# A change to a kernel

A Trainium2 kernel in raw Bass. Each change is traced through the code before it is run; then its result is given, and at the end why.

## The inputs

From the reference program:

~~~python
kernel_name = 'mk_adaln_d2_jaxref_r8_42ce68'
~~~

The reference program's inputs, by name, type and shape:

~~~text
L0_attn_x: float32 [2, 1024, 128]
L0_attn_W_rvk: float32 [384, 128]
L0_attn_W_out: float32 [128, 128]
L0_attn_time_decay: float32 [128]
L0_attn_time_first: float32 [128]
L0_ffn_Wr: float32 [128, 8]
L0_ffn_br: float32 [8]
L0_ffn_W1: float32 [8, 128, 512]
L0_ffn_b1: float32 [8, 512]
L0_ffn_W2: float32 [8, 512, 128]
L0_ffn_b2: float32 [8, 128]
L0_c: float32 [2, 128]
L0_wmod: float32 [128, 768]
L1_attn_time_maa_x: float32 [1, 1, 128]
L1_attn_time_maa_w: float32 [1, 1, 128]
L1_attn_time_maa_k: float32 [1, 1, 128]
L1_attn_time_maa_v: float32 [1, 1, 128]
L1_attn_time_maa_r: float32 [1, 1, 128]
L1_attn_time_maa_g: float32 [1, 1, 128]
L1_attn_maa_w1: float32 [128, 160]
L1_attn_maa_w2: float32 [5, 32, 128]
L1_attn_time_decay: float32 [1, 1, 128]
L1_attn_td_w1: float32 [128, 64]
L1_attn_td_w2: float32 [64, 128]
L1_attn_u: float32 [16, 8]
L1_attn_Wr: float32 [128, 128]
L1_attn_Wk: float32 [128, 128]
L1_attn_Wv: float32 [128, 128]
L1_attn_Wg: float32 [128, 128]
L1_attn_Wo: float32 [128, 128]
L1_attn_ln_g: float32 [128]
L1_attn_ln_b: float32 [128]
L1_ffn_W1: float32 [8, 512, 128]
L1_ffn_W2: float32 [8, 128, 512]
L1_ffn_Wr: float32 [8, 128]
L1_c: float32 [2, 128]
L1_wmod: float32 [128, 768]
~~~

## The kernel

This version passes the check below. Parts that the changes do not touch are left out, as marked.

~~~python
from contextlib import ExitStack
import numpy as np
import concourse.bass as bass
from concourse import mybir
F32 = mybir.dt.float32
F32R = mybir.dt.float32r
I32 = mybir.dt.int32
ALU = mybir.AluOpType
ACT = mybir.ActivationFunctionType
AX_X = mybir.AxisListType.X
P = 128
NB = 2
T = 1024
N = NB * T
BLK = 512
NBLK = N // BLK
BPB = T // BLK
NT = T // P
NE = 8
FH = 512
NC = FH // P
HALVES = 2 * NB
TOPK = 2
NQ = (TOPK * T + NE * (P - 1)) // P
# ... lines 25 to 27 left out
XG, WR, YR, HID = 8, 6, 8, 2
# ... lines 29 to 31 left out
HK = 8
EMIX = 32
EDEC = 64
LN_EPS = 1e-5
# ... lines 36 to 43 left out
NCOL = 16
MIXES = ("w", "k", "v", "r", "g")
SLOTS = BPB * HK
KVR_PAIR = ((0, 1, 3), (2, 0, 1))
TABLE = ("gelu_and_others", "silu_and_others")
EXP = ("natural_log_exp_and_others", "exp_and_others")
LOG = "natural_log_exp_and_others"
TANH = ("exp_and_others", "gelu_and_others", "silu_and_others", "sigmoid_and_others")
# ... lines 52 to 74 stand in the diff
    for _ in parts:
        pass
def merged(order, **streams):
    for parts in streams.values():
        next(parts, None)
    for item in order.split():
        for _ in range(int(item[1:] or 1)):
# ... lines 82 to 95 left out
def program(nc, x_d, wrvk_d, wout0_d, cols_d, wmod_d, wp_d, b1_d, b2_d, br_d, wr_d,
# ... lines 97 to 99 left out
    with ExitStack() as ctx:
        def sb(name, shape, dt=F32):
            return ctx.enter_context(nc.sbuf_tensor(name, shape, dt))
        def sem(name):
            return ctx.enter_context(nc.semaphore(name))
        x = sb("x", [P, N])
        H = sb("H", [P, NB, T + 1])
        w_ring = sb("w_ring", [P, WR, 2 * FH])
        xg = sb("xg", [P, XG, P])
        xs = sb("xs", [P, 2, GRP * P])
        hid = sb("hid", [P, HID, NC * P])
        ys = sb("ys", [P, YR, P])
        htok = sb("htok", [P, NT, P])
        v_hi = sb("v_hi", [P, T], F32R)
        v_lo = sb("v_lo", [P, T], F32R)
        sel = sb("sel", [P, HK, P], F32R)
# ... lines 116 to 122 stand in the diff
        cond = sb("cond", [P, 2 * NB])
        one_c = sb("one_c", [P, 2, 2, NB])
        gate = sb("gate", [P, 2, 2, NB])
        wdec = sb("wdec", [P, 1])
        b1 = sb("b1", [P, NE * NC])
        b2 = sb("b2", [P, P])
        br = sb("br", [P, NE])
        wr = sb("wr", [P, 2, NE])
        maaw1 = sb("maaw1", [P, 5 * EMIX])
        maaw2 = sb("maaw2", [P, P])
        maaw2g = sb("maaw2g", [EMIX, P])
        tdw1 = sb("tdw1", [P, EDEC])
        tdw2 = sb("tdw2", [EDEC, P])
        wproj = sb("wproj", [P, 5, P])
        consts = sb("consts", [P, 11, P])
        ident = consts[:, 9, :]
# ... lines 139 to 147 stand in the diff
        earlier = sb("earlier", [P, P])
        tile0 = sb("tile0", [P, NE * NT])
        fills = sb("fills", [P, NT])
        row1 = sb("row1", [P, TOPK * NT])
        small = sb("small", [P, 12, NT])
        sm3 = sb("sm3", [P, 5, NT, NE])
        taken = sb("taken", [P, 3, NE, NT])
# ... lines 155 to 175 left out
        at = [0]
        def blk(ap, i):
            return ap[:, i * BLK:(i + 1) * BLK]
        def view(width):
            a = arena[:, at[0]:at[0] + width]
            at[0] += width
            return a
        xc, sq = [None] * NB, [None] * NB
        xc[0], sq[0], xc[1], sq[1] = view(T), view(T), view(T), view(T)
        ln_end = at[0]
# ... lines 186 to 189 left out
        sel_raw = A0[1]["bb"][:, 0:HK * P].rearrange("p (j n) -> p j n", n=P)
        at[0] = ln_end
# ... lines 192 to 195 left out
        A1.append(A1[0] | {"G": xc[1]})
        y0, xx = [view(T), sq[1]], [view(T), late["xx"]]
        mixA, mixB, td1 = [view(T), late["mixA"]], [view(T), late["mixB"]], [view(T), late["td1"]]
        xf = [[view(T), view(T)], [late["xf0"], late["xf1"]]]
        yy = [xx[0], xf[0][1]]
        kv = [blk(mixA[0], i) for i in range(2)]
        prod = [blk(mixB[0], 0), blk(mixB[0], 1), blk(td1[0], 0)]
        S = [view(BLK + 1), view(BLK + 1)]
        PP = ctx.enter_context(nc.psum_tensor("PP", [P, 8, BLK], F32))
        def per_batch(name):
            return [sem(f"{name}{b}") for b in range(NB)]
        s_x = [sem(f"x_loaded{i}") for i in range(NBLK)]
# ... lines 208 to 213 stand in the diff
        s_mean, s_xc, s_sq = per_batch("ln_mean"), per_batch("ln_centred"), per_batch("ln_squared")
        s_var, s_dg, s_rs = per_batch("ln_var"), per_batch("ln_inverse_on_diagonal"), per_batch("ln_inverse_spread")
        s_h = per_batch("ln_h")
        s_xup = per_batch("x_updated")
        s_kvr = per_batch("attn0_products")
        s_ev0 = list(zip(per_batch("attn0_k_evacuated"), per_batch("attn0_v_evacuated"), per_batch("attn0_r_evacuated")))
        s_pp, s_arg = per_batch("attn0_running_max"), per_batch("attn0_exp_args")
# ... lines 221 to 224 left out
        s_logit, s_lev, s_lexp = sem("logits"), sem("logits_shifted"), sem("logits_exp")
        s_hps, s_htok, s_hrow = sem("h_turned"), sem("h_turned_copied"), sem("h_rows_stored")
        s_taken, s_rank, s_expert = sem("experts_taken"), sem("ranks_counted"), sem("block_experts")
        s_inrow, s_inv, s_idx = sem("slots_spread"), sem("slots_inverted"), sem("slot_indices")
        s_less, s_src = sem("second_less_first"), sem("slot_sources")
        s_b1q, s_b2q = sem("block_bias1"), sem("block_bias2")
        s_w = [sem(f"expert_loaded{p}") for p in range(WR)]
        s_xg = [sem(f"rows_gathered{p}") for p in range(XG)]
        s_xt, s_xs = sem("rows_turned"), sem("rows_turned_copied")
        s_p1, s_hid, s_p2, s_ys = sem("first_products"), sem("hidden"), sem("second_products"), sem("rows_weighted")
        s_sc = [sem(f"rows_scattered{p}") for p in range(YR)]
        s_yt = [sem(f"rows_of_tokens{k}") for k in range(BPB)]
        s_sum, s_fin = sem("token_sums"), sem("token_sums_turned")
        s_mx, s_mxa, s_mxd = sem("attn1_proj_products"), sem("attn1_act_read"), sem("attn1_dve_read")
        s_xmx, s_xf = sem("attn1_mixed_input"), sem("attn1_mix_ready")
        s_wexp, s_dec, s_G = sem("attn1_decay_rate"), sem("attn1_decay"), sem("attn1_output_gate")
        s_ruk, s_q, s_y0 = sem("attn1_ruk"), sem("attn1_q"), sem("attn1_y0")
# ... lines 242 to 248 stand in the diff
            return H[:, b, 1 + o:1 + o + BLK]
        def ln_bank(l, b, i):
            return PP[:, 4 + i if (l, b) == (0, 1) else 5 - i if (l, b) == (2, 1) else 6 + i, :]
        def side(i):
            return PP[:, 6 + i, :]
        def spread_bank(j):
            return PP[:, 5 if j % 2 else 6, :]
        def sums(h, k):
            return side(k) if h >= NB else turn if h else rest
# ... lines 258 to 268 left out
        NACT = sum(r == "act" for _, r in JOBS)
        NDVE = len(JOBS) - NACT
        def read_count(b, idx, i):
            who = JOBS[idx][1]
            before = sum(r == who for _, r in JOBS[:idx])
            jobs = NACT if who == "act" else NDVE
            return (s_mxa if who == "act" else s_mxd), BPB * (jobs * b + before) + i + 1
        def job(name):
            return [n for n, _ in JOBS].index(name)
# ... lines 278 to 282 left out
        def _(sp):
            sp.dma_start(cols[:], cols_d).then_inc(s_cols, 16)
            for i in range(BPB):
                sp.dma_start(blk(x, i), blk(x_d, i)).then_inc(s_x[i], 16)
            sp.dma_start(consts[:, HK:, :], const_d[:, 2 * HK:, :]).then_inc(s_const, 16)
            sp.dma_start(H[:, 0, 1:1 + 6 * P], wmod_d[:, 0, :]).then_inc(s_mod_in[0], 16)
            sp.dma_start(wrvk[:], wrvk_d).then_inc(s_a0w, 16)
            for i in range(BPB, NBLK):
                sp.dma_start(blk(x, i), blk(x_d, i)).then_inc(s_x[i], 16)
            sp.dma_start(H[:, 1, 1:1 + 6 * P], wmod_d[:, 1, :]).then_inc(s_mod_in[1], 16)
            sp.dma_start(wout0[:], wout0_d).then_inc(s_a0w, 16)
# ... lines 294 to 300 stand in the diff
            sp.dma_start(maaw1[:], maaw1_d).then_inc(s_a1w, 16)
            sp.dma_start(maaw2[:], maaw2_d[0:P, :]).then_inc(s_a1w, 16)
            sp.dma_start(maaw2g[:], maaw2_d[P:P + EMIX, :]).then_inc(s_a1w, 16)
            sp.dma_start(tdw1[:], tdw1_d).then_inc(s_a1w, 16)
            sp.dma_start(tdw2[:], tdw2_d).then_inc(s_a1w, 16)
            sp.dma_start(wproj[:], wproj_d).then_inc(s_a1w, 16)
            def load_w(h, q):
                n = NQ * h + q
                if n >= WR:
                    sp.wait_ge(s_p2, n - WR + 1)
                e = sp.value_load(expert[0:1, h % 2, q:q + 1], min_val=0, max_val=2 * NE - 1)
                sp.dma_start(w_ring[:, n % WR, :], wp_d[bass.ds(e, 1)].rearrange("o p n -> p (o n)")).then_inc(s_w[n % WR], 16)
# ... lines 313 to 318 stand in the diff
                    sp.wait_ge(s_sc[p], 16 * ((NQ * (h + 1) - 1 - p) // YR + 1))
                if h:
                    sp.wait_ge(s_fin, BPB * h)
                rows = y_rows[h].rearrange("(r t p) n -> p r t n", r=TOPK, p=P)
                for k in range(BPB):
                    part = slice(4 * k, 4 * k + 4)
                    for r in range(TOPK):
                        sp.dma_start(yt[:, r, part, :], rows[:, r, part, :]).then_inc(s_yt[k], 16)
# ... lines 327 to 331 left out
                    first_w(h + 1)
                rows_of_tokens(h)
                if h in (1, 2):
                    first_w(h + 1)
            for i in range(NBLK):
                sp.wait_ge(s_xup[i // BPB], 3 * BPB + i % BPB + 1)
                sp.dma_start(blk(out_d, i), blk(x, i)).then_inc(s_done, 16)
# ... lines 339 to 355 stand in the diff
                n = NQ * h + q
                if q == 0:
                    pool.wait_ge(s_src, h + 1)
                    pool.wait_ge(s_hrow, 16 * (h + 1))
                if n >= XG:
                    pool.wait_ge(s_xt, n - XG + 1)
# ... lines 362 to 380 left out
            merged(ORDER["POOL"], g=gathers(), s=scatters())
        @block.scalar
        def _(act):
# ... lines 384 to 388 left out
            act.wait_ge(s_cols, 16)
            table(TABLE[1])
            act.activation(cond[:], cols[:, C_COND:C_COND + 2 * NB], ACT.Silu).then_inc(s_silu, 1)
            table(*EXP)
            act.activation(wdec[:], cols[:, C_TD0:C_TD0 + 1], ACT.Exp).then_inc(s_silu, 1)
            def layer_norm(l, b):
# ... lines 395 to 402 stand in the diff
                    act.wait_ge(s_kvr[b], n + 1)
                    act.activation(A["KVR"[n]], pair(KVR_PAIR[b][n]), func).then_inc(s_ev0[b][n], 1)
                yield
                leave(0)
                yield
                leave(1)
# ... lines 409 to 425 left out
            def route(h):
                for k in range(2):
# ... lines 428 to 432 left out
                    act.activation(htok[:, 4 * k:4 * k + 4, :].rearrange("p t n -> p (t n)"), rest, ACT.Copy).then_inc(s_htok, 1)
# ... lines 434 to 441 left out
            def turned(h, g):
                n = NG * h + g
                last = in_group(g)[-1]
                act.wait_ge(s_xt, NQ * h + last + 1)
# ... lines 446 to 449 left out
                act.activation(xs[:, n % 2, 0:width], turn[:, 0:width], ACT.Copy).then_inc(s_xs, 1)
# ... lines 451 to 468 left out
            def weighted(h, q):
# ... lines 470 to 475 left out
                act.activation(ys[:, n % YR, :], PP[:, 2 + n % 2, 0:P], ACT.Copy,
# ... lines 477 to 492 left out
            def decay(b):
                for i in range(BPB):
                    at = blk(A1[b]["dec"], i)
                    act.wait_ge(*read_count(b, job("td2"), i))
                    table(*EXP)
                    act.activation(at, at, ACT.Exp, bias=cols[:, C_TD1:C_TD1 + 1]).then_inc(s_wexp, 1)
                for i in range(BPB):
                    at = blk(A1[b]["dec"], i)
                    act.wait_ge(s_wexp, BPB * b + i + 1)
                    act.activation(at, at, ACT.Exp, scale=-1.0).then_inc(s_dec, 1)
            def attn1_proj(b):
                for idx, (name, reader) in enumerate(JOBS):
                    if reader != "act":
                        continue
                    for i in range(BPB):
# ... lines 508 to 518 left out
                        elif name == "td2":
                            act.activation(blk(A1[b]["dec"], i), src, ACT.Copy).then_inc(s_mxa, 1)
                        elif name == "g":
                            act.activation(blk(A1[b]["G"], i), src, ACT.Copy).then_inc(s_mxa, 1)
                        else:
                            act.activation(blk(A1[b][name.upper()], i), src, ACT.Copy).then_inc(s_mxa, 1)
                    if name == "td2":
                        yield
                        decay(b)
            def output_gate(b):
                yield
                for i in range(BPB):
                    act.wait_ge(*read_count(b, job("g"), i))
                    table(TABLE[1])
                    act.activation(blk(A1[b]["G"], i), blk(A1[b]["G"], i), ACT.Silu).then_inc(s_G, 1)
# ... lines 534 to 541 stand in the diff
                yield from layer_norm(1, b)
                yield from route(b)
                yield from layer_norm(2, b)
                yield from attn1_proj(b)
                yield from output_gate(b)
                yield from group_norm(b)
                yield from layer_norm(3, b)
# ... lines 549 to 551 left out
        def _(pe):
            def modulation():
                for l in range(2):
# ... lines 555 to 557 left out
                    for j in range(6):
                        last = pe.matmul(mod_ps(l)[:, j * NB:(j + 1) * NB], H[:, l, 1 + j * P:1 + (j + 1) * P],
                                         cond[:, l * NB:(l + 1) * NB], start=True, stop=True)
                    last.then_inc(s_modps, 1)
            def layer_norm(l, b):
                k0 = BPB * l
                yield
                if (l, b) == (2, 0):
                    pe.wait_ge(s_h[1], 2 * BPB)
                    pe.wait_ge(s_a1w, 16 * 6)
                if (l, b) == (2, 1):
                    pe.wait_ge(s_hid, NC * NB * NQ)
                    pe.wait_ge(s_ys, NB * NQ)
                    pe.wait_ge(s_xup[0], 3 * BPB)
# ... lines 572 to 592 stand in the diff
                    if n == 0:
                        pe.wait_ge(s_a0w, 16)
                        pe.wait_ge(s_modc, 1)
                        pe.wait_ge(s_h[b], BPB)
                    if n == 1 and b == 0:
                        pe.wait_ge(s_modc, 2)
                    if b and n:
                        pe.wait_ge(s_ev0[0][n - 1], 1)
                    for i in range(BPB):
                        last = pe.matmul(PP[:, 2 * KVR_PAIR[b][n] + i, :], wrvk[:, at0:at0 + P],
                                         h_blk(BPB * b + i), start=True, stop=True)
                    last.then_inc(s_kvr[b], 1)
            def attn0_out(b):
# ... lines 606 to 610 left out
                else:
                    pe.wait_ge(s_h[0], 2 * BPB)
                for i in range(BPB):
                    pe.matmul(side(i), wout0[:], blk(A0[b]["p"], i), start=True, stop=True).then_inc(s_out0[b], 1)
            def route(h):
                F, b = h // NB, h % NB
                yield
# ... lines 618 to 624 stand in the diff
                    pe.wait_ge(s_idx, 1)
                if h == NB:
                    pe.wait_ge(s_h[1], 3 * BPB)
                if h == NB + 1:
                    pe.wait_ge(s_idx, h)
                for n in range(NT):
                    last = pe.matmul(rest[:, n * NE:(n + 1) * NE], H[:, b, 1 + n * P:1 + (n + 1) * P], wr[:, F, :],
                                     start=True, stop=True)
                last.then_inc(s_logit, 1)
                for k in range(2):
# ... lines 635 to 639 left out
                    for n in range(4):
                        at = 1 + (4 * k + n) * P
                        last = pe.transpose(rest[:, n * P:(n + 1) * P], H[:, b, at:at + P], ident)
                    last.then_inc(s_hps, 1)
# ... lines 644 to 647 left out
                pe.matmul(rest[:, 0:NE * NT], ones[:], taken[:, 2].rearrange("p e t -> p (e t)"), start=False, stop=True)
                pe.matmul(rest[:, NE * NT:NE * NT + NE], ones[:], taken[:, 1, :, NT - 1], start=True, stop=True,
                          skip_group_check=True).then_inc(s_rank, 1)
                for k in range(2):
                    yield
                    pe.wait_ge(s_inrow, 2 * h + k + 1)
                    for n in range(NT):
                        i = NT * k + n
                        last = pe.matmul(rest[:, 0:2 * NQ], inrow[b][:, i, :], inblk[:, i].rearrange("p a q -> p (a q)"),
                                         start=(i == 0), stop=(i == TOPK * NT - 1))
                last.then_inc(s_inv, 1)
            def turned(h, g):
# ... lines 660 to 662 left out
                for q in in_group(g):
# ... lines 664 to 666 left out
                    pe.transpose(turn[:, o:o + P], xg[:, m % XG, :], ident).then_inc(s_xt, 1)
            def stage1(h, q):
# ... lines 669 to 675 left out
                for c in range(NC):
                    last = pe.matmul(PP[:, n % 2, c * P:(c + 1) * P], w_ring[:, n % WR, c * P:(c + 1) * P],
                                     xs[:, g % 2, o:o + P], start=True, stop=True)
                last.then_inc(s_p1, 1)
            def stage2(h, q):
# ... lines 681 to 684 left out
                if h < NB:
                    if q == 0:
                        pe.wait_ge(s_b2q, h + 1)
                    pe.matmul(ps, b2q[:, h % 2, q:q + 1].broadcast_to([P, P]), b2[:], start=True, stop=False)
                for c in range(NC):
                    pe.wait_ge(s_hid, NC * n + c + 1)
                    last = pe.matmul(ps, hid[:, n % HID, c * P:(c + 1) * P], w_ring[:, n % WR, FH + c * P:FH + (c + 1) * P],
                                     start=(c == 0 and h >= NB), stop=(c == NC - 1))
                last.then_inc(s_p2, 1)
# ... lines 694 to 716 left out
            def finish(h):
                b = h % NB
                for k in range(BPB):
# ... lines 720 to 731 left out
                    for n in range(BLK // P):
                        last = pe.transpose(sums(h, k)[:, n * P:(n + 1) * P], yt[:, 0, 4 * k + n, :], ident)
                    last.then_inc(s_fin, 1)
            def attn1_proj(b):
                for idx, (name, reader) in enumerate(JOBS):
                    for i in range(BPB):
# ... lines 738 to 744 left out
                        if name in ("mixA", "mixB"):
                            pe.wait_ge(s_xmx, BPB * b + i + 1)
                            lhs, rows = (maaw1[:, 0:P], P) if name == "mixA" else (maaw1[:, P:5 * EMIX], EMIX)
                            src = y0[b]
# ... lines 749 to 767 left out
            def attn1_state(b):
                def bonus(i):
                    pe.wait_ge(s_ruk, BPB * b + i + 1)
                    if i:
                        pe.wait_ge(s_kv, SLOTS * b + HK * i)
                    pe.matmul(side(0), headones, blk(yy[b], i), start=True, stop=True).then_inc(s_q, 1)
                def spread(i, j):
                    n = SLOTS * b + HK * i + j
# ... lines 776 to 782 left out
                def gather(i, j):
                    n = SLOTS * b + HK * i + j
                    pe.wait_ge(s_prod, n + 1)
                    if i and j == 0:
                        pe.wait_ge(s_y, BPB * b + i)
                    pe.matmul(side(1), consts[:, j, :], prod[n % 3], start=(j == 0), stop=(j == HK - 1),
                              skip_group_check=True).then_inc(s_yps, 1)
                def inputs(i):
                    yield (ST_BLOCK * i)
                    bonus(i)
                    for j in range(HK):
                        yield (ST_BLOCK * i + ST_SPREAD + j)
                        spread(i, j)
                def sums(i):
                    for j in range(HK):
# ... lines 798 to 801 left out
                pe.wait_ge(s_mxd, BPB * NDVE * (b + 1))
                if b:
                    pe.wait_ge(s_idx, 3)
                yield from woven(chained(inputs(i) for i in range(BPB)), chained(sums(i) for i in range(BPB)))
            def group_norm(b):
                heads = P // HK
                yield
# ... lines 809 to 821 stand in the diff
                    pe.wait_ge(s_ge, BPB * b + i + 1)
                    for n in range(BLK // P):
                        last = pe.matmul(side(i)[:, n * P:(n + 1) * P], blk(yy[b], i)[:, n * P:(n + 1) * P], ident,
                                         start=True, stop=True)
                    last.then_inc(s_gr, 1)
                yield
                for i in range(BPB):
                    pe.wait_ge(s_yn, BPB * b + i + 1)
                    pe.matmul(side(i), wproj[:, 4, :], blk(y0[b], i), start=True, stop=True).then_inc(s_out1, 1)
# ... lines 831 to 845 left out
            merged(ORDER["PE"], a=batch(0), b=batch(1), m=modulation(), t=all_turned(), f=all_first(), s=all_second(),
                   e=finish(NB))
        @block.vector
        def _(dve):
            chain = [0]
            def link(ins):
                chain[0] += 1
                ins.then_inc(s_chain, 1)
                dve.wait_ge(s_chain, chain[0])
            def col(c):
                return cols[:, c:c + 1]
            def modulation():
                for l in range(2):
# ... lines 859 to 866 left out
                        dve.tensor_scalar(wdec[:], wdec[:], -1.0, None, ALU.mult).then_inc(s_mod, 1)
                    yield
                    link(dve.tensor_scalar(gate_sgn[:, l], ga, 0.0, 2.0, ALU.is_ge, ALU.mult))
                    link(dve.tensor_scalar(gate_sgn[:, l], gate_sgn[:, l], -1.0, None, ALU.add))
                    link(dve.tensor_tensor(gate_abs[:, l], gate_sgn[:, l], ga, ALU.mult))
                    link(dve.scalar_tensor_tensor(gate[:, l], gate_abs[:, l], GATE_FLOOR, gate_sgn[:, l], ALU.max,
# ... lines 873 to 921 stand in the diff
                prev = A["pp"][:, 0:T]
                dve.wait_ge(s_ev0[b][0], 1)
                dve.tensor_tensor_scan(A["pp"][:, 1:T + 1], wdec[:, 0:1].broadcast_to([P, T]), A["K"], NEG_BIG,
                                       ALU.add, ALU.max).then_inc(s_pp[b], 1)
                yield
                dve.wait_ge(s_pp[b], 1)
                dve.scalar_tensor_tensor(A["dE1"], prev, wdec[:, 0:1], A["pp"][:, 1:T + 1], ALU.add,
                                         ALU.subtract).then_inc(s_arg[b], 1)
                yield
                dve.tensor_tensor(A["dE2"], A["K"], A["pp"][:, 1:T + 1], ALU.subtract).then_inc(s_arg[b], 1)
# ... lines 932 to 935 left out
                dve.scalar_tensor_tensor(A["d2"], A["K"], col(C_U0), A["p"], ALU.add, ALU.subtract).then_inc(s_arg[b], 1)
                yield
                dve.tensor_tensor(A["d1"], prev, A["p"], ALU.subtract).then_inc(s_arg[b], 1)
# ... lines 939 to 979 left out
            def attn0_add(b):
                yield
                for i in range(BPB):
                    k = BPB * b + i
                    dve.wait_ge(s_out0[b], i + 1)
                    dve.scalar_tensor_tensor(blk(x, k), side(i), gate[:, 0, 0, b:b + 1], blk(x, k),
                                             ALU.mult, ALU.add).then_inc(s_xup[b], 1)
            def over_experts(k):
                return small[:, k, :].unsqueeze(2).broadcast_to([P, NT, NE])
            def route(h):
# ... lines 990 to 993 left out
                if F == 0:
                    dve.wait_ge(s_small, 16 * 4)
                    dve.tensor_tensor(sm3[:, 0], logits, br[:].unsqueeze(1).broadcast_to([P, NT, NE]), ALU.add).then_inc(s_lev, 1)
# ... lines 997 to 999 left out
                dve.wait_ge(s_const, 16)
                def pick(k, onehot):
                    link(dve.tensor_reduce(small[:, k, :], sm3[:, 0], AX_X, ALU.max))
                    link(dve.tensor_tensor(sm3[:, 2], sm3[:, 0], over_experts(k), ALU.is_equal))
                    link(dve.tensor_tensor(sm3[:, 2], sm3[:, 2], ranks, ALU.mult))
                    link(dve.tensor_reduce(small[:, k + 1, :], sm3[:, 2], AX_X, ALU.max))
                    link(dve.tensor_tensor(sm3[:, onehot], sm3[:, 2], over_experts(k + 1), ALU.is_equal))
# ... lines 1007 to 1012 left out
                dve.tensor_tensor(flat[2], flat[1], flat[0], ALU.subtract).then_inc(s_taken, 1)
                dve.tensor_tensor(small[:, 7, :], small[:, 5, :], small[:, 3, :], ALU.subtract).then_inc(s_less, 1)
# ... lines 1015 to 1017 left out
                link(dve.tensor_tensor(full[:], count.unsqueeze(2).broadcast_to([P, NE, NT]),
                                       fills[:].unsqueeze(1).broadcast_to([P, NE, NT]), ALU.is_gt))
                link(dve.tensor_reduce(blocks[:, 0, :], full[:], AX_X, ALU.add))
                link(dve.tensor_tensor_scan(blocks[:, 1, :], ones[:, 0:NE], blocks[:, 0, :], 0.0, ALU.mult, ALU.add))
                link(dve.tensor_tensor(blocks[:, 2, :], blocks[:, 1, :], blocks[:, 0, :], ALU.subtract))
                link(dve.scalar_tensor_tensor(place[:], blocks[:, 2, :].unsqueeze(2).broadcast_to([P, NE, NT]), float(P),
                                              rest[:, 0:NE * NT].rearrange("p (e t) -> p e t", t=NT), ALU.mult, ALU.add))
                link(dve.tensor_tensor(mine[:], sm3[:, 3:5],
                                       place[:].rearrange("p e t -> p t e").unsqueeze(1).broadcast_to([P, TOPK, NT, NE]), ALU.mult))
                link(dve.tensor_reduce(spot[:, 0].rearrange("p (k t) -> p k t", k=TOPK), mine[:], AX_X, ALU.add))
                link(dve.tensor_scalar(spot[:, 2], spot[:, 0], 0.5 - P / 2, P * ROUND, ALU.add, ALU.add))
                link(dve.scalar_tensor_tensor(spot[:, 3], spot[:, 2], P * ROUND, spot[:, 0], ALU.subtract, ALU.subtract))
                yield
                half = TOPK * NT // 2
                dve.tensor_tensor(ohq[:], blockat[:].unsqueeze(1).broadcast_to([P, TOPK * NT, NQ]),
                                  spot[:, 2].unsqueeze(2).broadcast_to([P, TOPK * NT, NQ]), ALU.is_equal)
# ... lines 1034 to 1037 left out
                dve.tensor_tensor(inblk[:, :, 0, :], ohq[:], row1[:].unsqueeze(2).broadcast_to([P, TOPK * NT, NQ]), ALU.mult)
                gates = small[:, 9:9 + TOPK, :].rearrange("p k t -> p (k t)")
                dve.tensor_tensor(inblk[:, :, 1, :], ohq[:], gates.unsqueeze(2).broadcast_to([P, TOPK * NT, NQ]), ALU.mult)
                dve.tensor_tensor(inrow[b][:, 0:half], upneg[:].unsqueeze(1).broadcast_to([P, half, P]),
                                  spot[:, 3, 0:half].unsqueeze(2).broadcast_to([P, half, P]), ALU.is_equal).then_inc(s_inrow, 1)
                dve.tensor_tensor(inrow[b][:, half:], upneg[:].unsqueeze(1).broadcast_to([P, half, P]),
                                  spot[:, 3, half:].unsqueeze(2).broadcast_to([P, half, P]), ALU.is_equal).then_inc(s_inrow, 1)
                yield
                link(dve.tensor_tensor(over[:], blocks[:, 1, :].unsqueeze(1).broadcast_to([P, NQ, NE]),
                                       upto[:, 0:NQ].unsqueeze(2).broadcast_to([P, NQ, NE]), ALU.is_le))
# ... lines 1048 to 1051 left out
                if F == 0:
                    yield
                    dve.wait_ge(s_small, 16 * 4)
                    dve.tensor_scalar(b2q[:, p, :], who[:, 1, :], pidx[:, 0:1], None, ALU.is_equal).then_inc(s_b2q, 1)
                    dve.wait_ge(s_hrow, 16 * (h + 1))
                    link(dve.tensor_tensor(over[:], upto[:, 0:NE].unsqueeze(1).broadcast_to([P, NQ, NE]),
                                           who[:, 1, :].unsqueeze(2).broadcast_to([P, NQ, NE]), ALU.is_equal))
                    link(dve.tensor_tensor(b1x, over[:].unsqueeze(2).broadcast_to([P, NQ, NC, NE]),
                                           b1[:].rearrange("p (e c) -> p c e", c=NC).unsqueeze(1).broadcast_to([P, NQ, NC, NE]),
# ... lines 1061 to 1066 left out
                link(dve.tensor_scalar(skip[:], rest[:, 0:NQ], 0.0, NOWHERE, ALU.is_equal, ALU.mult))
                dve.tensor_copy(slot_gate[:, p, :], rest[:, NQ:2 * NQ])
                dve.scalar_tensor_tensor(dest[:, p, :], rest[:, 0:NQ], -1.0, skip[:], ALU.add, ALU.add).then_inc(s_idx, 1)
            def finish(h):
# ... lines 1071 to 1076 left out
                for k in range(BPB):
                    yield
                    dve.wait_ge(s_fin, BPB * h + k + 1)
                    at = blk(x, BPB * b + k)
                    dve.scalar_tensor_tensor(at, sums(h, k), gate[:, F, 1, b:b + 1], at, ALU.mult, ALU.add).then_inc(s_xup[b], 1)
            def attn1_proj(b):
                for i in range(BPB):
                    yield
                    h = h_blk(BPB * b + i)
                    hprev = H[:, b, i * BLK:(i + 1) * BLK]
                    dve.wait_ge(s_h[b], BPB * 3)
                    link(dve.tensor_tensor(blk(xx[b], i), hprev, h, ALU.subtract))
                    dve.scalar_tensor_tensor(blk(y0[b], i), blk(xx[b], i), col(C_MAA), h, ALU.mult, ALU.add).then_inc(s_xmx, 1)
                users = [job(n) for n in ("td1", "k", "v", "r", "g")]
                f = 0
                for idx, (name, reader) in enumerate(JOBS):
                    if reader != "dve":
                        continue
                    for i in range(BPB):
                        yield
                        at = blk(xf[b][f % 2], i)
# ... lines 1098 to 1100 left out
                        dve.scalar_tensor_tensor(at, job_bank(b, idx, i), col(C_MAA + 1 + f), blk(xx[b], i), ALU.add,
                                                 ALU.mult).then_inc(s_mxd, 1)
                        dve.wait_ge(*read_count(b, idx, i))
                        dve.tensor_tensor(at, at, h_blk(BPB * b + i), ALU.add).then_inc(s_xf, 1)
                    f += 1
            def attn1_state(b):
                A = A1[b]
                def outer(i, j):
                    n = SLOTS * b + HK * i + j
# ... lines 1110 to 1113 left out
                def state(i, j):
                    n = SLOTS * b + HK * i + j
# ... lines 1116 to 1124 left out
                    dve.tensor_tensor_scan(S[n % 2][:, 1:BLK + 1], blk(A["dec"], i), kv[n % 2], start, ALU.mult,
                                           ALU.add).then_inc(s_S, 1)
                    if i == 0:
                        dve.wait_ge(s_S, n + 1)
                        link(dve.tensor_copy(carry[:, j:j + 1], S[n % 2][:, BLK:BLK + 1]))
                    dve.wait_ge(s_S, n + 1)
                    dve.tensor_tensor(prod[n % 3], blk(A["R"], i), S[n % 2][:, 0:BLK], ALU.mult).then_inc(s_prod, 1)
                def bonus(i):
                    dve.wait_ge(s_q, BPB * b + i + 1)
                    dve.tensor_tensor(blk(y0[b], i), blk(A["V"], i), side(0), ALU.mult).then_inc(s_y0, 1)
                def take(i):
                    dve.wait_ge(s_yps, SLOTS * b + HK * (i + 1))
                    dve.wait_ge(s_y0, BPB * b + i + 1)
                    dve.tensor_tensor(blk(yy[b], i), blk(y0[b], i), side(1), ALU.add).then_inc(s_y, 1)
                def states(i):
                    yield (ST_BLOCK * i + 2)
                    bonus(i)
                    for j in range(HK + 1):
                        yield (ST_BLOCK * i + ST_OUTER + j)
                        if j < HK:
# ... lines 1145 to 1155 left out
                for i in range(BPB):
                    dve.scalar_tensor_tensor(blk(yy[b], i), blk(A["R"], i), col(C_U1), blk(A["K"], i), ALU.mult,
# ... lines 1158 to 1161 left out
                for k in range(2):
                    link(dve.memset(S[k][:, 0:1], 0.0))
                dve.tensor_copy(v_hi[:], A["V"]).then_inc(s_vsp, 1)
                dve.wait_ge(s_vsp, 2 * b + 1)
                dve.tensor_tensor(v_lo[:], A["V"], v_hi[:].bitcast(F32), ALU.subtract).then_inc(s_vsp, 1)
                yield from woven(chained(states(i) for i in range(BPB)), takes())
            def group_norm(b):
# ... lines 1169 to 1189 stand in the diff
                                             ALU.mult).then_inc(s_yn, 1)
                yield
                for i in range(BPB):
                    k = BPB * b + i
                    dve.wait_ge(s_out1, k + 1)
                    dve.scalar_tensor_tensor(blk(x, k), side(i), gate[:, 1, 0, b:b + 1], blk(x, k),
                                             ALU.mult, ALU.add).then_inc(s_xup[b], 1)
# ... lines 1197 to 1216 left out
            merged(ORDER["DVE"], a=batch(0), b=batch(1), m=modulation(), e=finish(NB))
def kernel(**inputs):
# ... lines 1219 to 1221 left out
    I = {k: np.asarray(v) for k, v in inputs.items()}
# ... lines 1223 to 1234 left out
    def expert_pack(w1, w2):
        w2 = w2.reshape(NE, NC, P, P).transpose(0, 2, 1, 3).reshape(NE, P, FH)
        return np.concatenate([w1, w2], axis=2)
    rows = np.arange(P)
    head, within = rows // HK, rows % HK
    same = (head[:, None] == head[None, :])
    consts = np.zeros((P, 19, P), f32)
    for j in range(HK):
        m = (same & (within == j)[:, None]).astype(f32)
        consts[:, j, :] = m
        consts[:, HK + j, :] = m.T
# ... lines 1246 to 1248 left out
    arrays = {
# ... lines 1250 to 1258 left out
        "b2": I["L0_ffn_b2"],
# ... lines 1260 to 1279 left out
~~~

## The check

Each version is built for the chip and then run in the instruction-level simulator with its race detector on. The run must end, and the outputs must be finite and agree with the reference within bounds. A version can fail by a data race, a semaphore race, a deadlock, NaN or inf, wrong values, a read of memory that it has not written, or a refusal by the build. The simulator fills memory that was never written with NaN and refuses most reads of bytes that still belong to an earlier tile.

## Change 1, to the kernel above

~~~diff
--- before.py
+++ after.py
@@ -52,23 +52,23 @@
 SIGMOID = "sigmoid_and_others"
 ORDER = {
     "POOL":
-        "g15 s g2 s2 g3 s g s g2 s6 g2 s2 g2 s2 g2 s2 g s2 g2 s2 g2 s2 g2 s2 g2 s g2 s2 g2 s g4 s17 g12 s g4 "
-        "s g4 s g s g2 s19 g7 s g2 s2 g s g s g2 s2 g s g s2 g s g s g3 s2 g s2 g2 s7",
+        "g23 s23 g23 s23 g20 s5 g3 s18 g12 s2 g4 s g7 s20",
     "ACT":
-        "a b a9 b2 a3 b2 t b2 h t h b2 t w h t w2 h2 w b w h2 w2 t h2 w b w b2 h2 w2 t h2 w2 h2 w2 t h2 w2 h2 "
-        "w2 t h2 w2 h t h w2 t h2 w2 h t h w h w2 h a w h t h w2 h2 w a w a17 t h2 w2 h w h w h w t h2 w2 h w "
-        "h2 w2 h a w h2 w2 a b2 a3 b17 t2 h t w h w h w t h w h w h w h w t h w h w h w h w t h b w h2 w2 h t "
-        "h w2 b h w h2 w2 h2 w b w b h b h w2 t h w t h2 w2 h t w h w h2 w2 h t w h2 w2 h w h w t h2 w2 h2 w2 "
-        "t h2 w2 h2 w2 t h2 w2 h w",
+        "a b a9 b4 a3 b2 t h b t b h t w h w t h w h w2 h2 w2 t h2 b w2 h2 w2 t h2 w2 h2 w2 t h2 w b w h2 b w "
+        "b w h2 w2 h2 w2 t h w t h a t w h w t h w h2 w2 a6 h a12 t w h2 w2 h w h t h w2 h2 w2 h t h w2 h w "
+        "h2 w2 h2 w a w h w h w a b2 a3 b6 t b5 t b6 t h2 w2 h w t h2 w2 h w h t h w2 h2 w2 h w t h w h2 w2 h "
+        "b w t h w h2 w2 h2 w2 h2 b w2 h w b3 t h w t h2 w2 h w t h2 w2 t h2 w2 t h2 w2 h2 w h t h2 w2 t h w "
+        "h w2 h w2 h w h w h2 w2 h w",
     "PE":
-        "a m a b m a4 b a b a2 b2 a b a6 t f t f3 t s2 t s f t b s b s b f2 s2 b f2 t b s b s b f b f s2 b2 "
-        "f2 t s2 f2 s2 f2 t s2 f2 s2 f2 t s2 f2 s t s f2 s2 f t f s f a s2 a f a s a t f2 s a s t f2 s a s "
-        "a26 f2 a t a4 s a2 s a2 f a2 s a2 f a s f a3 s a5 f2 a2 s a2 s a2 f a2 s a f2 a s a s a f a s a f2 "
-        "s2 a3 b a b a b3 a b a3 b4 a2 b22 t b t f t s b4 t f b2 s b2 f b2 s b2 f b s t f b3 s f b5 s f b2 s "
-        "b2 f b2 s b2 t f b s f b s f b s b f b s b t f2 s2 b f2 s b s b f b s f2 s b s f2 b s b s b f2 b s2 "
-        "b2 e2 t f s t f2 s2 f t s f s f2 s2 f t s f2 s2 f s f s t f2 s2 f2 s2 t f2 s2 f2 s2 t f2 s2 f s b2",
+        "a m a b m a b a3 b a2 b a b2 a7 t f t f2 s t s t f s f s2 t f2 b s2 f2 t b s2 f2 b s2 f2 t b s2 f2 b "
+        "s2 f2 b s2 f2 b s2 f2 b s2 f2 s2 b2 t f s a t a f a s t f a s t f a s f t f s2 a10 f a17 s f a f t s "
+        "a2 s a2 f a2 s a2 f2 a2 s a2 s a t f2 a3 s2 a4 f a f s a2 s a2 f a2 s a2 f2 a s a s f a f a s a s f "
+        "a s f s a3 b2 a b a b2 a b a3 b5 a2 b7 t b6 t b4 t b4 f2 b t s2 b2 f b2 s b2 f2 b2 s b2 s b2 t f b s "
+        "f2 b3 s2 b4 t b f2 s b2 s b2 f b2 s f b2 s b t f2 b s b s b f b s f b s f2 s2 b f2 s2 b f2 b s2 b f "
+        "s b5 e b2 e t f s t f2 s2 f s t f2 s2 t f2 s2 t f2 s2 f2 s2 f t f s t f2 s2 f s f s2 f s f s f2 s2 f "
+        "s b2",
     "DVE":
-        "a2 m2 a3 b m2 a15 b a b a b a3 b a b a5 b24 a49 b a b2 a3 b6 a b a3 b a b47 e4 b4",
+        "a2 m2 a m2 a2 b a15 b a b2 a b a2 b2 a b a5 b20 a47 b4 a3 b4 a b a3 b2 a b40 e b3 e2 b e b4",
 }
 ST_BLOCK, ST_SPREAD, ST_OUTER, ST_GATHER, ST_TAKE = HK + 2, 2, 3, 5, HK + 6
 def run(parts):
@@ -116,7 +116,8 @@
         cols = sb("cols", [P, NCOL])
         wrvk = sb("wrvk", [P, 3 * P])
         wout0 = sb("wout0", [P, P])
-        jmean = sb("jmean", [P, P])
+        centre = sb("centre", [P, P])
+        mean_c = sb("mean_c", [P, 1])
         mod = sb("mod", [P, 2, 6, NB])
         gate_abs = sb("gate_abs", [P, 2, 2, NB])
         gate_sgn = sb("gate_sgn", [P, 2, 2, NB])
@@ -139,9 +140,10 @@
         headones = consts[:, 8, :]
         ranks = consts[:, 10, 0:NT * NE].rearrange("p (t e) -> p t e", e=NE)
         ones = sb("ones", [P, P])
-        ln_rs = sb("ln_rs", [P, 3, BPB, BLK // P])
+        ln_rs = sb("ln_rs", [P, NB, 3, BPB, BLK // P])
         gn_rs = sb("gn_rs", [P, 3, BPB, BLK // P, P // HK])
-        headmean = sb("headmean", [P, P])
+        headcentre = sb("headcentre", [P, P])
+        headmean = sb("headmean", [P, P // HK])
         carry = sb("carry", [P, HK])
         upto = sb("upto", [P, P])
         pidx = sb("pidx", [P, 1])
@@ -208,6 +210,7 @@
         s_cols, s_small, s_mod_in = sem("cols_loaded"), sem("small_loaded"), per_batch("mod_loaded")
         s_a0w, s_a1w = sem("attn0_weights_loaded"), sem("attn1_weights_loaded")
         s_const, s_sel, s_set = sem("consts_loaded"), sem("selectors_loaded"), sem("constants_set")
+        s_part, s_centre = sem("head_shares"), sem("centre_set")
         s_silu, s_modps, s_mod = sem("cond_silu"), sem("mod_products"), sem("mod_ready")
         s_modc = sem("mod_copied")
         s_chain = sem("dve_chain")
@@ -242,7 +245,7 @@
         s_vsp, s_vb, s_kv = sem("attn1_v_split"), sem("attn1_v_spread"), sem("attn1_kv")
         s_S, s_prod, s_yps, s_y = sem("attn1_state"), sem("attn1_r_state"), sem("attn1_y_added"), sem("attn1_y")
         s_gm, s_gc, s_gs, s_gv = sem("gn_mean"), sem("gn_centred"), sem("gn_squared"), sem("gn_var")
-        s_ge, s_gr = sem("gn_inverse_expanded"), sem("gn_inverse_spread")
+        s_grs, s_ge, s_gr = sem("gn_inverse"), sem("gn_inverse_expanded"), sem("gn_inverse_spread")
         s_yn, s_out1, s_done = sem("attn1_gated"), sem("attn1_out"), sem("out_stored")
         def h_blk(i):
             b, o = i // BPB, (i % BPB) * BLK
@@ -294,7 +297,7 @@
             sp.dma_start(sel_raw, const_d[:, 0:HK, :]).then_inc(s_sel, 16)
             sp.dma_start(consts[:, 0:HK, :], const_d[:, HK:2 * HK, :]).then_inc(s_sel, 16)
             sp.dma_start(b1[:], b1_d).then_inc(s_small, 16)
-            sp.wait_ge(s_set, 3)
+            sp.wait_ge(s_set, 5)
             sp.dma_start(b2[0:NE, :], b2_d).then_inc(s_small, 16)
             sp.dma_start(br[:], br_d.partition_broadcast(P)).then_inc(s_small, 16)
             sp.dma_start(wr[:], wr_d).then_inc(s_small, 16)
@@ -313,6 +316,8 @@
             def first_w(h):
                 sp.wait_ge(s_expert, h + 1)
                 for q in range(WR):
+                    if q == 2 and h != 1:
+                        sp.wait_ge(s_xt, NQ * h + 1)
                     load_w(h, q)
             def rows_of_tokens(h):
                 for p in range(YR):
@@ -339,17 +344,20 @@
             sp.wait_ge(s_done, 16 * NBLK)
         @block.gpsimd
         def _(pool):
-            pool.memset(jmean[:], 1.0 / P).then_inc(s_set, 1)
+            pool.iota(upto[:], [[1, P]], 0, 0, allow_small_or_imprecise_dtypes=True).then_inc(s_set, 1)
+            pool.iota(pidx[:], [[0, 1]], 0, 1, allow_small_or_imprecise_dtypes=True).then_inc(s_set, 1)
+            pool.memset(mean_c[:], 1.0 / P).then_inc(s_set, 1)
             pool.memset(ones[:], 1.0).then_inc(s_set, 1)
             pool.memset(b2[:], 0.0).then_inc(s_set, 1)
             pool.memset(H[:, :, 0:1], 0.0).then_inc(s_set, 1)
-            pool.iota(upto[:], [[1, P]], 0, 0, allow_small_or_imprecise_dtypes=True).then_inc(s_set, 1)
-            pool.iota(pidx[:], [[0, 1]], 0, 1, allow_small_or_imprecise_dtypes=True).then_inc(s_set, 1)
             pool.iota(tile0[:], [[0, NE], [1, NT]], 0, 0, allow_small_or_imprecise_dtypes=True).then_inc(s_set, 1)
             pool.iota(fills[:], [[P, NT]], 0, 0, allow_small_or_imprecise_dtypes=True).then_inc(s_set, 1)
             pool.iota(row1[:], [[P, TOPK * NT]], 1, 1, allow_small_or_imprecise_dtypes=True).then_inc(s_set, 1)
             pool.wait_ge(s_const, 16)
-            pool.tensor_scalar(headmean[:], headones, 1.0 / HK, None, ALU.mult).then_inc(s_set, 1)
+            pool.tensor_scalar(headmean[:], headones[:, 0:P:HK], 1.0 / HK, None, ALU.mult).then_inc(s_set, 1)
+            pool.tensor_scalar(headcentre[:], headones, -1.0 / HK, None, ALU.mult).then_inc(s_part, 1)
+            pool.wait_ge(s_part, 1)
+            pool.tensor_tensor(headcentre[:], headcentre[:], ident, ALU.add).then_inc(s_set, 1)
             pool.wait_ge(s_sel, 32)
             pool.tensor_copy(sel[:], sel_raw).then_inc(s_set, 1)
             def gather(h, q):
@@ -395,8 +403,9 @@
                 k0 = BPB * l
                 yield
                 for i in range(BPB):
-                    act.wait_ge(s_xc[b], k0 + i + 1)
-                    act.activation(blk(sq[b], i), blk(xc[b], i), ACT.Square).then_inc(s_sq[b], 1)
+                    act.wait_ge(s_mean[b], k0 + i + 1)
+                    act.activation(blk(sq[b], i), ln_bank(l, b, i), ACT.Square).then_inc(s_sq[b], 1)
+                    act.activation(blk(xc[b], i), ln_bank(l, b, i), ACT.Copy).then_inc(s_xc[b], 1)
             def attn0(b):
                 A = A0[b]
                 def leave(n, func=ACT.Copy):
@@ -534,8 +543,9 @@
             def group_norm(b):
                 yield
                 for i in range(BPB):
-                    act.wait_ge(s_gc, BPB * b + i + 1)
-                    act.activation(blk(yy[b], i), blk(y0[b], i), ACT.Square).then_inc(s_gs, 1)
+                    act.wait_ge(s_gm, BPB * b + i + 1)
+                    act.activation(blk(yy[b], i), side(i), ACT.Square).then_inc(s_gs, 1)
+                    act.activation(blk(y0[b], i), side(i), ACT.Copy).then_inc(s_gc, 1)
             def batch(b):
                 yield from layer_norm(0, b)
                 yield from attn0(b)
@@ -572,21 +582,29 @@
                 for i in range(BPB):
                     if l == 0:
                         pe.wait_ge(s_x[BPB * b + i], 16)
-                        pe.wait_ge(s_set, 2)
+                        pe.wait_ge(s_centre, 1)
                     else:
                         pe.wait_ge(s_xup[b], k0 - BPB + i + 1)
-                    pe.matmul(ln_bank(l, b, i), jmean[:], blk(x, BPB * b + i), start=True, stop=True).then_inc(s_mean[b], 1)
-                yield
-                for i in range(BPB):
+                    pe.matmul(ln_bank(l, b, i), centre[:], blk(x, BPB * b + i), start=True, stop=True).then_inc(s_mean[b], 1)
+                yield
+                for i in range(BPB):
+                    if l == 0:
+                        pe.wait_ge(s_set, 4)
                     pe.wait_ge(s_sq[b], k0 + i + 1)
+                    pe.wait_ge(s_xc[b], k0 + i + 1)
                     for n in range(BLK // P):
                         last = pe.matmul(ln_bank(l, b, i)[:, n:n + 1], blk(sq[b], i)[:, n * P:(n + 1) * P],
-                                         jmean[:, 0:1], start=True, stop=True)
+                                         mean_c[:], start=True, stop=True)
                     last.then_inc(s_var[b], 1)
                 yield
                 for i in range(BPB):
-                    pe.wait_ge(s_dg[b], k0 + i + 1)
-                    pe.matmul(ln_bank(l, b, i), ones[:], blk(sq[b], i), start=True, stop=True).then_inc(s_rs[b], 1)
+                    if l == 0:
+                        pe.wait_ge(s_const, 16)
+                    pe.wait_ge(s_dg[b], l + 1)
+                    for n in range(BLK // P):
+                        last = pe.matmul(ln_bank(l, b, i)[:, n * P:(n + 1) * P],
+                                         ln_rs[:, b, 1, i, n:n + 1].broadcast_to([P, P]), ident, start=True, stop=True)
+                    last.then_inc(s_rs[b], 1)
             def attn0(b):
                 for n, at0 in enumerate((2 * P, P, 0)):
                     yield
@@ -618,7 +636,7 @@
                 pe.wait_ge(s_h[b], BPB * (2 * F + 2))
                 pe.wait_ge(s_small, 16 * 4)
                 pe.wait_ge(s_const, 16)
-                pe.wait_ge(s_set, 11)
+                pe.wait_ge(s_set, 12)
                 if h == 0:
                     pe.wait_ge(s_ev0[1][0], 1)
                 if h == 1:
@@ -809,13 +827,14 @@
                 for i in range(BPB):
                     pe.wait_ge(s_kv, SLOTS * (b + 1))
                     pe.wait_ge(s_y, BPB * (b + 1))
-                    pe.matmul(side(i), headmean[:], blk(yy[b], i), start=True, stop=True).then_inc(s_gm, 1)
+                    pe.matmul(side(i), headcentre[:], blk(yy[b], i), start=True, stop=True).then_inc(s_gm, 1)
                 yield
                 for i in range(BPB):
                     pe.wait_ge(s_gs, BPB * b + i + 1)
+                    pe.wait_ge(s_gc, BPB * b + i + 1)
                     for n in range(BLK // P):
                         last = pe.matmul(side(i)[:, n * heads:(n + 1) * heads], blk(yy[b], i)[:, n * P:(n + 1) * P],
-                                         headmean[:, 0:P:HK], start=True, stop=True)
+                                         headmean[:], start=True, stop=True)
                     last.then_inc(s_gv, 1)
                 yield
                 for i in range(BPB):
@@ -873,49 +892,45 @@
                                                   ALU.mult))
             def routing_constants():
                 yield
+                dve.wait_ge(s_set, 2)
+                dve.tensor_scalar(centre[:], upto[:], pidx[:, 0:1], -1.0 / P, ALU.is_equal, ALU.add).then_inc(s_centre, 1)
+                yield
                 dve.wait_ge(s_set, 9)
                 dve.tensor_scalar(earlier[:], upto[:], pidx[:, 0:1], None, ALU.is_gt)
                 dve.tensor_scalar(upneg[:], upto[:], -1.0, None, ALU.mult)
                 dve.tensor_scalar(blockat[:], upto[:, 0:NQ], float(P), P * ROUND, ALU.mult, ALU.add)
                 link(dve.tensor_scalar(tile0[:], tile0[:], 0.0, None, ALU.is_gt))
-            def inverse_root(at):
+            def inverse_root(at, ready):
                 v, y, w = at
                 link(dve.tensor_scalar(y.bitcast(I32), v.bitcast(I32), -0.5, ROOT_START, ALU.mult, ALU.add))
-                for _ in range(3):
+                for n in range(3):
                     link(dve.scalar_tensor_tensor(w, y, -0.5, v, ALU.mult, ALU.mult))
                     link(dve.tensor_tensor(w, w, y, ALU.mult))
-                    link(dve.scalar_tensor_tensor(y, w, 1.5, y, ALU.add, ALU.mult))
+                    better = dve.scalar_tensor_tensor(y, w, 1.5, y, ALU.add, ALU.mult)
+                    if n < 2:
+                        link(better)
+                better.then_inc(ready, 1)
             def layer_norm(l, b):
                 half, L = l % 2, l // 2
                 k0 = BPB * l
                 yield
                 for i in range(BPB):
-                    dve.wait_ge(s_mean[b], k0 + i + 1)
-                    dve.tensor_tensor(blk(xc[b], i), blk(x, BPB * b + i), ln_bank(l, b, i), ALU.subtract).then_inc(s_xc[b], 1)
-                yield
-                for i in range(BPB):
                     dve.wait_ge(s_var[b], k0 + i + 1)
-                    link(dve.tensor_scalar(ln_rs[:, 0, i, :], ln_bank(l, b, i)[:, 0:BLK // P], LN_EPS, None, ALU.add))
-                inverse_root([ln_rs[:, n].rearrange("p k t -> p (k t)") for n in range(3)])
-                if l == 0:
-                    dve.wait_ge(s_const, 16)
-                for i in range(BPB):
-                    dve.tensor_tensor(blk(sq[b], i).rearrange("p (t n) -> p t n", n=P),
-                                      ident.unsqueeze(1).broadcast_to([P, BLK // P, P]),
-                                      ln_rs[:, 1, i, :].unsqueeze(2).broadcast_to([P, BLK // P, P]),
-                                      ALU.mult).then_inc(s_dg[b], 1)
+                    link(dve.tensor_scalar(ln_rs[:, b, 0, i, :], ln_bank(l, b, i)[:, 0:BLK // P], LN_EPS, None, ALU.add))
+                inverse_root([ln_rs[:, b, n].rearrange("p k t -> p (k t)") for n in range(3)], s_dg[b])
                 for i in range(BPB):
                     yield
                     k = BPB * b + i
                     dve.wait_ge(s_mod, 2 if k0 + b == 0 else 3)
                     dve.wait_ge(s_rs[b], k0 + i + 1)
+                    dve.wait_ge(s_xc[b], k0 + i + 1)
                     link(dve.scalar_tensor_tensor(blk(xc[b], i), blk(xc[b], i), one_c[:, L, half, b:b + 1],
                                                   ln_bank(l, b, i), ALU.mult, ALU.mult))
                     dve.tensor_scalar(h_blk(k), blk(xc[b], i), mod[:, L, 3 * half, b:b + 1], None, ALU.add).then_inc(s_h[b], 1)
             def attn0_exponents(b):
                 A = A0[b]
                 yield
-                dve.wait_ge(s_set, 11)
+                dve.wait_ge(s_set, 12)
                 dve.memset(A["pp"][:, 0:1], NEG_BIG)
                 dve.memset(A["aa"][:, 0:1], 0.0)
                 link(dve.memset(A["bb"][:, 0:1], 0.0))
@@ -1169,21 +1184,18 @@
                 k0 = BPB * b
                 yield
                 for i in range(BPB):
-                    dve.wait_ge(s_gm, k0 + i + 1)
-                    dve.wait_ge(s_y, BPB * (b + 1))
-                    dve.tensor_tensor(blk(y0[b], i), blk(yy[b], i), side(i), ALU.subtract).then_inc(s_gc, 1)
-                yield
-                for i in range(BPB):
                     dve.wait_ge(s_gv, k0 + i + 1)
                     link(dve.tensor_scalar(gn_rs[:, 0, i].rearrange("p t h -> p (t h)"), side(i)[:, 0:BLK // HK],
                                            GN_EPS, None, ALU.add))
-                inverse_root([gn_rs[:, n].rearrange("p k t h -> p (k t h)") for n in range(3)])
+                inverse_root([gn_rs[:, n].rearrange("p k t h -> p (k t h)") for n in range(3)], s_grs)
+                dve.wait_ge(s_grs, b + 1)
                 for i in range(BPB):
                     dve.tensor_copy(blk(yy[b], i).rearrange("p (t h k) -> p t h k", h=P // HK, k=HK),
                                     gn_rs[:, 1, i].unsqueeze(3).broadcast_to([P, BLK // P, P // HK, HK])).then_inc(s_ge, 1)
                 for i in range(BPB):
                     yield
                     dve.wait_ge(s_gr, k0 + i + 1)
+                    dve.wait_ge(s_gc, k0 + i + 1)
                     dve.wait_ge(s_G, k0 + i + 1)
                     link(dve.scalar_tensor_tensor(blk(y0[b], i), blk(y0[b], i), col(C_LNG), side(i), ALU.mult, ALU.mult))
                     dve.scalar_tensor_tensor(blk(y0[b], i), blk(y0[b], i), col(C_LNB), blk(A1[b]["G"], i), ALU.add,
~~~

### Trace

1. The hunks, in order.
 - `ORDER`: all four interleavings.
 - `jmean` becomes `centre`; `mean_c` is new.
 - `ln_rs` gains an NB axis; `headcentre` is new; `headmean` shrinks to [P, 16].
 - Semaphores `s_part`, `s_centre`, `s_grs` are new.
 - SP: `s_set` threshold 3 to 5; `first_w` waits on `s_xt`.
 - Pool: constants reordered, `headcentre` built.
 - ACT: `layer_norm` and `group_norm` read PSUM (ln_bank, side 6/7) and write sq/xc, yy/y0.
 - PE: centring matmuls, `mean_c`, a spread from `ln_rs` and `ident`; route threshold 11 to 12.
 - DVE: `centre`, `inverse_root(at, ready)`, both subtractions and the diagonal removed.

2. `s_set` now counts upto 1, pidx 2, mean_c 3, ones 4, b2 5, H 6, tile0 7, fills 8, row1 9, headmean 10, headcentre 11, sel 12. SP needs the b2 memset: 5. DVE `centre` needs upto and pidx: 2. PE `mean_c` needs 3 and waits 4. `routing_constants` needs row1 at most: 9. Route and the exponents need sel: 12. Every threshold agrees.

3. Does Pool read its own unfinished `headcentre`? `pool.wait_ge(s_part, 1)` stands between the two instructions, which covers the Trainium skill's GPSIMD warning that consecutive Pool instructions are not a barrier. `headones` and `ident` arrive with `s_const`. The value is ident minus same/8, which is symmetric, so the matmul gives y minus its head mean. PE reaches group_norm after route's `s_set` 12.

4. `centre` = (column == partition) − 1/128, released by `s_centre`. PE's first layer_norm waits for it. If `routing_constants` leads batch(0), as the old a2/m2 pattern suggests (its call is left out), DVE's a1 makes it. That step waits only for two iotas.

5. Layer norm, l=0, b=0: PE writes banks 6 and 7 and `s_mean` reaches 1, 2. ACT waits i+1, then Square to sq and Copy to xc. PE writes columns 0..3 of the same bank after `s_sq` and `s_xc` reach i+1, so ACT has finished both reads. DVE reads after `s_var`. No two engines meet in a bank.

6. Spread: `inverse_root` increments `s_dg[b]` once per call, and PE waits l+1: 1, 2, 3, 4 for l=0..3. The increment is on the last write of y, after linked reads of both variance banks. The stationary is rs[p] in every column and the moving operand is ident, so out[m,c] = rs[c]: right values. Four 128-column outputs fill one bank, and nothing accumulates.

7. The final `better` is not linked. Does DVE read y next? In layer_norm it never reads y before PE does. In group_norm `dve.wait_ge(s_grs, b + 1)` precedes the copy. When the other batch interleaves it uses its own `ln_rs[:, b]`. The next layer of the same batch rewrites y only after DVE waited `s_rs`, so PE has read it.

8. xc moves from a DVE to an ACT writer. DVE's h instructions read xc; PE's next mean waits `s_xup[b]`, which follows PE's use of h and a DVE add. `A1[1]["G"]` is xc[1]: its last reader increments `s_yn`, then `s_out1`, `s_xup`, `s_mean` lead to ACT. DVE's read of xc waits `s_xc`.

9. Group norm: ACT overwrites yy[b] block i after `s_gm`, whose matmul read it. y0[1] is sq[1]; `take` read it before `s_y`, and PE waits `s_y` for all blocks before the first product. PE's variance waits `s_gs` and `s_gc`. DVE overwrites yy after `s_gv` for both blocks. DVE's y0 read waits `s_gc`. This closes.

10. `first_w(h)`: with h=0, q=2 waits `s_xt` ≥ 1. The first transpose needs gathers and routing, not expert weights, and the small loads were issued earlier. With h=2 it waits 47, after `rows_of_tokens(1)`; with h=3 it waits 70, after `rows_of_tokens(2)`. Those transposes need token rows already queued. h=1 is exempt, and is apparently the one called before `rows_of_tokens(0)`. No cycle shows.

11. Pool order: gathers 23+23+20+3+12+4+7 = 92 and scatters 23+23+5+18+2+1+20 = 92, which is 4·NQ with NQ = 23. Can g23 before any scatter lock? Gather 22 waits `s_xt` ≥ 15. `in_group` is left out; the t/f spacing fits groups of 1,2,2,4,4,4,4,2, so transpose 14 lies in the sixth t. PE reaches that t after nine f and seven s. ACT's fifth t follows six w; h 7 and 8 follow it. With YR = 8 the first w that needs a scatter is the ninth. So gather 22 is released first.

12. Second trip: the 46th gather waits `s_xt` ≥ 38, local transpose 14. All 23 earlier scatters are done, so w up to local 7 run; PE has seven s before that t. The a steps between need `finish(0)`, whose scatters came in the first s23. Third: g20 waits up to 58, local 11. Last: g12 waits 73, g4 waits 77, and g7 waits 84 with three h=3 scatters done, so w up to eleven may run. All close.

13. DVE step counts: a was 89, now 85: one more yield in routing_constants, four fewer in layer norms, one fewer in group_norm. b was 92, now 87, five fewer. m and e stay 4. ACT's a is 37 in both. These agree with the generators.

14. Early interleaving. PE: a1 m a2 b1 m a3 b2 a4-6 b3 a7-8 b4 a9 b5-6 a10-16. DVE: a1-2 m2 a3 m2 a4-5 b1 a6-20 b2 a21 b3-4. DVE a3 needs PE a2, which needs ACT a1. PE a3 needs DVE a3. DVE b1 needs PE b2, which needs ACT b1. PE b4 needs DVE b3, which needs PE b3. Route h=0 waits `s_ev0[1][0]`, whose product is b4, before a11. ACT runs b2-5 before a11. The later exponent steps of ACT's attn0 are left out, so that part rests on what is printed: the required kvr products (b4-6) come after PE a9, which needs ACT's ln(1,0) squares. The earlier order had the same need already met by a10, because its b2-3 also waited on products after a9.

15. Operands: ACT reads PSUM and writes SBUF fp32; Pool touches SBUF only; the broadcast stationary has the same form as `b2q`. SBUF grows 512 − 448 + 96 + 4 = 164 bytes per partition. Three more semaphores are added.

16. Forecast: no fault found. The riskiest new access is ACT's second read of the layer norm bank before PE overwrites it, closed by `pe.wait_ge(s_xc[b], k0 + i + 1)`. The remaining risk is a cycle in the reordered streams through omitted lines.

Verdict before the run: it passes the check (chance of passing: 82 in 100).

### Result

The version passed the check. It also gave the right result on a Trainium2 chip.

## Why change 1 passed

A near version failed with a data race:

~~~text
RaceCondition: Single-core race (core 0)
WRITE(b2) without proper synchronization with prior op WRITE(b2) which is Pool instruction #10, but this WRITE is only synchronized with Pool instructions through #8. The current op is SDMA packets on HWDGE queue of SP (qSPDynamicHW) engines 0,1,2,3,4,5,6,7 (#13 on engine 0).
Prior Instruction I-1522 :  PL Memset out=[dt.float32@b2_set:[[128, 128], [1, 128]]] mode=Const constant=0  update:S[constants_set]++1
[cut]
~~~

From that version to this one (the hunks that bear on the fault; 2 others are left out):

~~~diff
--- before.py
+++ after.py
@@ -284,5 +298,5 @@
             sp.dma_start(consts[:, 0:HK, :], const_d[:, HK:2 * HK, :]).then_inc(s_sel, 16)
             sp.dma_start(b1[:], b1_d).then_inc(s_small, 16)
-            sp.wait_ge(s_set, 3)
+            sp.wait_ge(s_set, 5)
             sp.dma_start(b2[0:NE, :], b2_d).then_inc(s_small, 16)
             sp.dma_start(br[:], br_d.partition_broadcast(P)).then_inc(s_small, 16)
~~~

The change moves the `b2` memset on Pool from third to fifth place among the `s_set` increments: upto 1, pidx 2, mean_c 3, ones 4, b2 5. SP then loads rows 0 to 7 of the same buffer with `sp.dma_start(b2[0:NE, :], b2_d)`. Only `sp.wait_ge(s_set, 5)` keeps that DMA behind the memset.

The near version has `sp.wait_ge(s_set, 3)` with the memset still fifth. Its message fits: the write is "only synchronized with Pool instructions through #8", while the memset is #10, two instructions later, as 5 is two above 3. On the old kernel 3 was right, since the order there was jmean, ones, b2.

On a chip a late memset could zero loaded bias rows; that version was not run there. The rule comes from the code and the message: a counting wait covers a producer only if it reaches that producer's place in the increment order.

The other thresholds agree with the new order: the new wait for `centre` is 2, PE's first-layer wait goes from 2 to 4 and covers `mean_c` (third), the wait for row1 stays 9 because row1 is still ninth, and the waits for sel go from 11 to 12. The new ACT reads of PSUM are closed by PE's waits on `s_sq` and `s_xc`, and on `s_gs` and `s_gc`, before it rewrites the bank.

The trace in hindsight. The forecast was right. Step 2 decided it: "SP needs the b2 memset: 5."

False steps:
- Step 11, "ACT's fifth t follows six w; h 7 and 8 follow it": seven w and seven h precede it.
- Step 11, groups "1,2,2,4,4,4,4,2": that makes eight, but both PE and ACT run seven t before f or w reaches 23. Step 12's "that t" inherits this.
- Step 14, "(b4-6) come after PE a9": b4 precedes a9; b5-6 follow.
- Step 14, "its b2-3 also waited on products after a9": this fails only if read as PE's own b2-3, where the old order places b2 before a7 and b3 before a8.

Steps 4, 10, 11, 12 and 14 leaned on left-out lines. The pass settles the doubt over a cycle in the reordered streams.

To carry over. When increments of a shared counting semaphore are reordered, number them again and check each wait against the place of the producer it protects, including DMAs that overwrite a memset buffer.
